# A change to a kernel

A Trainium2 kernel in raw Bass. Each change is traced through the code before it is run; then its result is given, and at the end why.

## The inputs

From the reference program:

~~~python
kernel_name = 'mk_cond_seq_d4_seqx_r4_98c09a'
~~~

The reference program's inputs, by name, type and shape:

~~~text
x: float32 [2, 1024, 256]
cond_1024: float32 [2, 256]
L0_cond_attention_weights: float32 [256, 16]
L0_cond_temperature: float32 [1, 1, 16]
L0_cond_values: float32 [256, 16, 64]
L0_cond_operator: float32 [1024, 256]
L0_cond_ff1: float32 [512, 256]
L0_cond_ff1_bias: float32 [1, 1, 256]
L0_cond_ff2: float32 [256, 256]
L0_cond_ff2_bias: float32 [1, 1, 256]
L0_cond_ln_gamma: float32 [256]
L0_cond_ln_beta: float32 [256]
L1_cond_norm1_w: float32 [256]
L1_cond_film1_w: float32 [256, 512]
L1_cond_film1_b: float32 [512]
L1_cond_q_w: float32 [256, 256]
L1_cond_q_b: float32 [256]
L1_cond_k_w: float32 [256, 256]
L1_cond_k_b: float32 [256]
L1_cond_v_w: float32 [256, 256]
L1_cond_v_b: float32 [256]
L1_cond_proj_w: float32 [256, 256]
L1_cond_proj_b: float32 [256]
L1_cond_norm2_w: float32 [256]
L1_cond_film2_w: float32 [256, 512]
L1_cond_film2_b: float32 [512]
L1_cond_mlp_w1: float32 [256, 1024]
L1_cond_mlp_b1: float32 [1024]
L1_cond_mlp_w2: float32 [1024, 256]
L1_cond_mlp_b2: float32 [256]
L2_cond_ln_g: float32 [256]
L2_cond_ln_b: float32 [256]
L2_cond_Wg: float32 [256, 256]
L2_cond_bg: float32 [256]
L2_cond_Wb: float32 [256, 256]
L2_cond_bb: float32 [256]
L2_cond_Wqkv: float32 [768, 256]
L2_cond_bqkv: float32 [768]
L2_cond_Wp: float32 [256, 256]
L2_cond_bp: float32 [256]
L2_cond_W1: float32 [1024, 256]
L2_cond_b1: float32 [1024]
L2_cond_W2: float32 [256, 1024]
L2_cond_b2: float32 [256]
L3_cond_W_ada: float32 [256, 256]
L3_cond_b_ada: float32 [256]
L3_cond_ln1_g: float32 [256]
L3_cond_ln1_b: float32 [256]
L3_cond_Wqkv: float32 [3072, 256]
L3_cond_qn_g: float32 [64]
L3_cond_qn_b: float32 [64]
L3_cond_kn_g: float32 [64]
L3_cond_kn_b: float32 [64]
L3_cond_Wout: float32 [256, 1024]
L3_cond_mlp_g: float32 [256]
L3_cond_mlp_b: float32 [256]
L3_cond_Wgate: float32 [8, 256]
L3_cond_fc1s: float32 [8, 1024, 256]
L3_cond_b1s: float32 [8, 1024]
L3_cond_fc2s: float32 [8, 256, 1024]
L3_cond_b2s: float32 [8, 256]
~~~

## The kernel

This version passes the check below. Parts that the changes do not touch are left out, as marked.

~~~python
from contextlib import ExitStack
import concourse.bass as bass
from concourse import mybir
F32 = mybir.dt.float32
BF16 = mybir.dt.bfloat16
F32R = mybir.dt.float32r
U32 = mybir.dt.uint32
ALU = mybir.AluOpType
ACT = mybir.ActivationFunctionType
AX = mybir.AxisListType
P = 128
B, S, D = 2, 1024, 256
T = B * S // P
TB = S // P
KF = D // P
C = 512
NC = B * S // C
TC = C // P
H = 16
PASSES = ((0, 0), (0, 1), (1, 0))
E = 8
CAP = B * S // E
CT = CAP // P
class Semaphores:
    def __init__(self, nc):
        self.nc, self.held = nc, []
# ... lines 27 to 35 left out
class Stage:
    def __init__(self, nc, sems, name):
        self.nc, self.sems, self.name, self.ctx = nc, sems, name, ExitStack()
# ... lines 39 to 43 left out
    def sb(self, name, shape, dt=F32):
        return self.ctx.enter_context(self.nc.sbuf_tensor(f"{self.name}_{name}", shape, dt))
    def ps(self, name, shape=(P, C), dt=F32):
# ... lines 47 to 51 left out
class Film:
    M = 2 * D // P
    def __init__(self, s, g, w, banks):
        self.g, self.w, self.banks, M = g, w, banks, self.M
        self.fw = [s.sb(f"film_w{i}", [P, KF, 2 * D]) for i in range(2)]
        self.fb = [s.sb(f"film_b{i}", [P, M]) for i in range(2)]
        self.nw = [s.sb(f"film_n{i}", [P, KF]) for i in range(2)]
        self.raw = s.sb("film_raw", [P, 2, M, B])
        self.loaded, self.summed, self.read, self.made = (s.sem(f"film_{n}") for n in ("loaded", "summed", "read", "made"))
    def sp_load(self, sp):
        w = self.w
        for kf in range(KF):
# ... lines 64 to 92 left out
class LaterGains:
    HD = 64
    def __init__(self, s, g, w2, w3, film, banks):
        self.g, self.w2, self.w3, self.film, self.banks = g, w2, w3, film, banks
        self.wgT, self.wbT, self.waT = (s.sb(f"later_{n}", [P, KF, D]) for n in ("wgT", "wbT", "waT"))
        self.condB = s.sb("later_condB", [P, KF, B, P])
        self.lg, self.lb, self.bg, self.bb, self.ba, self.l1b, self.l1g = (
            s.sb(f"later_{n}", [P, KF]) for n in ("lg", "lb", "bg", "bb", "ba", "l1b", "l1g"))
        self.rlg, self.rlb, self.rbg, self.rbb = (s.sb(f"later_{n}", [P, D]) for n in ("rlg", "rlb", "rbg", "rbb"))
        self.gm, self.bt = s.sb("later_gm", [P, KF, B]), s.sb("later_bt", [P, KF, B])
        self.rg = s.sb("later_rg", [P, B, D])
        self.sc = s.sb("later_silu", [P, KF, B])
        self.loaded, self.kept, self.spread, self.silus, self.cols, self.rows, self.step_, self.read = (
            s.sem(f"later_{n}") for n in ("loaded", "kept", "spread", "silu", "col_sums", "row_sums", "step", "read"))
        self.steps = 0
# ... lines 108 to 166 left out
            self.step(dve, dve.tensor_scalar(g["shift3"][:, k, :], colb[:, (2 * KF + k) * B:(2 * KF + k + 1) * B],
                                             self.ba[:, k:k + 1], self.l1b[:, k:k + 1], ALU.add, ALU.add))
        dve.tensor_copy(g["gain3"][:, :, :], self.l1g[:, :].unsqueeze(2).broadcast_to([P, KF, B])).then_inc(self.read, 1)
# ... lines 170 to 189 left out
class CentredWeights:
    HD = 64
    NQ = 3 * H * 64
    def __init__(self, s, g, w):
        self.g, self.w = g, w
        self.raw = s.sb("centre_raw", [P, self.NQ])
        self.tree, self.mean = s.sb("centre_tree", [P, 2 * H, self.HD // 2]), s.sb("centre_mean", [P, 2 * H])
        self.sums = 0
        self.loaded, self.kept, self.totals, self.means, self.centred, self.rounded, self.rest = (
            s.sem(f"centre_{n}") for n in ("loaded", "kept", "totals", "means", "centred", "rounded", "rest"))
# ... lines 200 to 211 left out
    def pool_centre(self, pool, k):
# ... lines 213 to 226 left out
        for i in range(3):
            at = slice(i * 2 * C, (i + 1) * 2 * C)
            hi, lo = (self.g[n][:, k * self.NQ + i * 2 * C:k * self.NQ + (i + 1) * 2 * C] for n in ("w3hi", "w3lo"))
# ... lines 230 to 232 left out
def layer0(nc, sems, g, x, w, w1, w2, w3, nt):
    EPS_ATT, EPS_LN = 1e-30, 1e-6
    FT = H * 64 // P
    with Stage(nc, sems, "l0") as s:
        X, xT = g["X"], g["xT"]
        aw = s.sb("aw", [P, KF, H])
        val = [s.sb(f"val_{n}", [P, KF, H * 64], F32R) for n in ("hi", "lo")]
        op = [s.sb(f"op_{n}", [P, FT, D], F32R) for n in ("hi", "lo")]
        ff1 = s.sb("ff1", [P, 2 * KF, D])
        ff1o = [s.sb(f"ff1o_{n}", [P, KF, D], F32R) for n in ("hi", "lo")]
# ... lines 243 to 248 left out
        cp = [s.sb(f"csum_{n}", [P, KF, C], F32R) for n in ("hi", "lo")]
# ... lines 250 to 257 left out
        ap = [s.sb(f"aT_{n}", [P, 3, C], F32R) for n in ("hi", "lo")]
        oT = s.sb("oT", [P, KF, C])
        oTp = [s.sb(f"oT_{n}", [P, KF, C], F32R) for n in ("hi", "lo")]
# ... lines 261 to 281 left out
        ident = g["ident"]
# ... lines 283 to 439 left out
        def _(pe):
# ... lines 441 to 450 left out
            def score(c):
# ... lines 452 to 546 left out
        def _(dve):
# ... lines 548 to 580 left out
            PIECES = 4
# ... lines 582 to 624 left out
            for c in range(NC):
# ... lines 626 to 660 left out
                for t in range(TC):
# ... lines 662 to 664 left out
                    to = X if c == NC - 1 else res
                    dve.tensor_tensor(to[:, tt, :], bank[4 + t // 2][:, (t % 2) * D:(t % 2 + 1) * D], res[:, tt, :],
                                      ALU.add).then_inc(f2d, 1)
class NormTurn:
    def __init__(self, s, X, gain, shift, ident, banks, eps, mean=True, bufs=2, name="norm"):
        self.X, self.gain, self.shift, self.ident, self.banks = X, gain, shift, ident, banks
        self.eps, self.mean, self.bufs = eps, mean, bufs
        self.st, self.mv = s.sb(f"{name}_st", [P, T, 6]), s.sb(f"{name}_mv", [P, T, 2])
        self.rstd, self.sq = s.sb(f"{name}_rstd", [P, T]), s.sb(f"{name}_sq", [P, T])
        self.xn = s.sb(f"{name}_xn", [P, 2 * TC, D])
        self.out = s.sb(f"{name}_out", [P, bufs, KF, C])
        self.chain, self.inverse, self.root = s.sem(f"{name}_chain"), s.sem(f"{name}_inverse"), s.sem(f"{name}_root")
        self.normed, self.turned, self.ready = s.sem(f"{name}_normed"), s.sem(f"{name}_turned"), s.sem(f"{name}_ready")
        self.steps = 0
# ... lines 679 to 721 left out
        for kf in range(KF):
# ... lines 723 to 728 left out
        for kf in range(KF):
# ... lines 730 to 734 left out
class CarriedNorm(NormTurn):
    FIRST, SMALL = slice(0, TC * D), 3840
    def __init__(self, sems, carry, X, eps, mean, name):
        self.X, self.eps, self.mean, self.bufs, self.steps = X, eps, mean, 2, 0
        at = self.SMALL
        self.xnA = carry[:, self.FIRST].rearrange("p (t d) -> p t d", d=D)
        self.st = carry[:, at:at + 6 * T].rearrange("p (t n) -> p t n", n=6)
        self.mv = carry[:, at + 6 * T:at + 8 * T].rearrange("p (t n) -> p t n", n=2)
        self.rstd, self.sq = carry[:, at + 8 * T:at + 9 * T], carry[:, at + 9 * T:at + 10 * T]
        self.chain, self.inverse, self.root, self.normed, self.turned, self.ready = (sems.sem(f"{name}_{n}") for n in (
            "chain", "inverse", "root", "normed", "turned", "ready"))
    def attach(self, s, gain, shift, ident, banks):
        self.gain, self.shift, self.ident, self.banks = gain, shift, ident, banks
# ... lines 748 to 757 left out
def layer1_qkv(nc, sems, g, w, norm):
    with Stage(nc, sems, "l1qkv") as s:
        full, vf = s.sb("qk", [P, 2 * KF, C]), s.sb("v", [P, TC, D])
        X = g["X"]
# ... lines 762 to 767 left out
        nt = norm.attach(s, g["gain"][:, 0], g["shift"][:, 0], g["ident"], bank[0:2])
        chain0, inverse0, root0, gained0, done0 = (s.sem(f"l0_{n}") for n in ("chain", "inverse", "root", "gained", "done"))
        loaded, scaled, qks, qkc, vs, vc, qkh, qkl, vh, vl = (s.sem(n) for n in (
            "loaded", "bias_scaled", "qk_sum", "qk_copied", "v_sum", "v_copied", "qk_hi", "qk_lo", "v_hi", "v_lo"))
# ... lines 772 to 884 left out
def layer1_attention(nc, sems, g, w, nt):
    with Stage(nc, sems, "l1att") as s:
        X, qp, kp, vp, ident = g["X"], g["qp"], g["kp"], g["vp"], g["ident"]
        wp, bp = s.sb("wp", [P, KF, D]), g["l1_bp"]
        prob = s.sb("prob", [P, 2, S])
        pT = [s.sb(f"pT_{n}", [P, 2, TB, C], F32R) for n in ("hi", "lo")]
        oT = g["l1_oT"]
        nmax, total, inv = (s.sb(n, [P, T]) for n in ("nmax", "total", "inv"))
        score = [s.ps(f"score{i}", (P, S)) for i in range(2)]
        ring = [s.ps(f"ring{i}") for i in range(2)]
        ob = [s.ps(f"out{i}") for i in range(KF)]
        (loaded, xbs, scores, maxes, exps, filled, his, emptied, outs, outc, inverse) = (s.sem(n) for n in (
            "loaded", "bias_added", "scores", "maxes", "exps", "ring_filled", "turned_hi", "ring_emptied", "out_sum",
            "out_copied", "inverse"))
# ... lines 899 to 1006 left out
        def _(act):
            def high(t):
                for half in range(2):
# ... lines 1010 to 1013 left out
                    act.activation(place(0, t, half), ring[use % 2][:, :].rearrange("p (k q) -> p k q", k=TC),
                                   ACT.Copy).then_inc(his, 1)
            for t in range(T + 1):
# ... lines 1017 to 1027 left out
                if t >= 1 and t % TC == 0:
# ... lines 1029 to 1031 left out
                    for m in range(KF):
                        act.wait_ge(outs, gr * KF + m + 1)
                        act.activation(oT[:, m, :], ob[m][:, :], ACT.Copy).then_inc(outc, 1)
def layer1_mlp(nc, sems, g, w, w2nd, norm, nxt):
    F = 4 * D // P
    with Stage(nc, sems, "l1mlp") as s:
        X = g["X"]
# ... lines 1039 to 1042 left out
        yp = [s.sb(f"y_{n}", [P, 2, F, C], F32R) for n in ("hi", "lo")]
        w1p = [s.sb(f"w1_{n}", [P, KF, 4 * D], F32R) for n in ("hi", "lo")]
        w2p = [s.sb(f"w2_{n}", [P, F, D], F32R) for n in ("hi", "lo")]
        xp = [s.sb(f"x_{n}", [P, 2, KF, C], F32R) for n in ("hi", "lo")]
        bank = [s.ps(f"bank{i}") for i in range(8)]
        nt = norm.attach(s, g["gain"][:, 1], g["shift"][:, 1], g["ident"], bank[0:2])
# ... lines 1049 to 1052 left out
        wloaded, loaded = [s.sem(f"w{i + 1}_loaded") for i in range(2)], s.sem("biases_loaded")
# ... lines 1054 to 1059 left out
        def _(sp):
# ... lines 1061 to 1065 left out
            for to, src in ((g["w2qkvT"], w2nd["WqkvT"]), (g["w2pT"], w2nd["WpT"])):
                sp.dma_start(to.rearrange("p (k n) -> p k n", k=KF), src.rearrange("(k p) n -> p k n", p=P)).then_inc(kept, 16)
# ... lines 1068 to 1071 left out
        def _(pool):
            pool.wait_ge(xhs, KF)
            for q, (src, hi, lo) in enumerate(quarters):
# ... lines 1075 to 1077 left out
                pool.tensor_tensor(lo, src, hi.bitcast(F32), ALU.subtract).then_inc(wls, 1)
            pool.wait_ge(loaded, 32)
            for c in range(NC):
# ... lines 1081 to 1084 left out
                for j in range(F):
                    n = c * F + j
                    pool.wait_ge(yhs, n + 1)
                    pool.tensor_tensor(yp[1][:, c % 2, j, :], y[:, n % 4, :], yp[0][:, c % 2, j, :].bitcast(F32),
                                       ALU.subtract).then_inc(yls, 1)
        @block.scalar
        def _(act):
            def high(quads):
                for q in quads:
                    src, hi, lo = quarters[q]
                    if q >= 2:
                        act.wait_ge(wloaded[q // 4], 16)
                    act.activation(hi, src, ACT.Copy).then_inc(whs, 1)
# ... lines 1098 to 1119 left out
        def _(pe):
            nt.pe_turn(pe, 0)
            def down(c):
# ... lines 1123 to 1154 left out
        def _(dve):
            def split(c):
# ... lines 1157 to 1161 left out
                for kf in range(KF):
                    dve.wait_ge(xhs, c * KF + kf + 1)
                    dve.tensor_tensor(xp[1][:, c % 2, kf, :], nt.out[:, c % 2, kf, :], xp[0][:, c % 2, kf, :].bitcast(F32),
                                      ALU.subtract).then_inc(xls, 1)
# ... lines 1166 to 1172 left out
            for q in range(2):
                src, hi, lo = quarters[q]
                dve.wait_ge(whs, q + 1)
                dve.tensor_tensor(lo, src, hi.bitcast(F32), ALU.subtract).then_inc(first_lo, 1)
            nt.dve_stats(dve, 3)
            split(0)
            for c in range(NC):
                for j in range(F):
# ... lines 1181 to 1188 left out
                    if j == 2 and c + 1 < NC:
                        split(c + 1)
# ... lines 1191 to 1193 left out
                    residual(c - 1)
            dve.wait_ge(downc, (NC - 1) * TC)
            nxt.dve_stats(dve, 2)
            dve.wait_ge(nt.turned, 3 * KF)
# ... lines 1198 to 1220 stand in the diff
        self.ob = [s.ps(f"out{i}") for i in range(2)]
        self.loaded = [s.sem(f"loaded{i}") for i in range(2)]
        self.vloaded = [s.sem(f"v_loaded{i}") for i in range(2)]
        self.stored = [s.sem(f"stored{i}") for i in range(2)]
        (self.scores, self.maxes, self.exps, self.invs, self.scaled, self.turned, self.emptied_d, self.emptied_a,
         self.outs, self.ocopied) = (s.sem(n) for n in (
             "scores", "maxes", "exps", "inverses", "scaled", "turned", "emptied_by_dve", "emptied_by_act",
             "out_sum", "out_copied"))
        self.q, self.k = parts
    def need(self, eng, sem, value):
        if value > 0:
            eng.wait_ge(sem, value)
    PREFETCH, ROUND = H + 4, 5 * TB
    def sp_program(self, sp):
        def load(n):
# ... lines 1236 to 1242 stand in the diff
            sp.dma_start(self.vs[:, n % 2, :, :],
                         self.V[b, :, :, at:at + self.hd].rearrange("k p c -> p k c")).then_inc(self.vloaded[n % 2], 16)
        def store(n):
# ... lines 1246 to 1252 stand in the diff
        for n in range(self.N + 2):
            if n + 1 < self.N:
                load(n + 1)
            if n >= 2:
# ... lines 1257 to 1259 left out
            if 0 <= n - self.PREFETCH < NC // B * self.side.LOADS:
                if n == self.PREFETCH:
                    for u in range(2):
                        sp.wait_ge(self.stored[u], 16 * H)
                self.side.sp_load(sp, *divmod(n - self.PREFETCH, self.side.LOADS))
        for u in range(2):
            sp.wait_ge(self.stored[u], 16 * self.N)
    def pe_program(self, pe):
        def score(g):
            n, t = divmod(g, TB)
            u = n % 2
# ... lines 1271 to 1281 stand in the diff
            self.need(pe, self.emptied_d, g)
            self.need(pe, self.emptied_a, g)
            for kk in range(TB):
                for half in range(2):
                    r = slice(half * P // 2, (half + 1) * P // 2)
                    mm = pe.transpose(self.ring[half][:, kk * P // 2:(kk + 1) * P // 2],
                                      self.prob[r, g % 4, kk * P:(kk + 1) * P], self.ident[r, r])
                    if kk == TB - 1:
                        mm.then_inc(self.turned, 1)
        def mix(n, kk):
            if kk == 0:
# ... lines 1293 to 1295 left out
                self.need(pe, self.ocopied, n - 1)
            for c in range(2):
                mm = pe.matmul(self.ob[n % 2][c * self.hd:(c + 1) * self.hd, :], self.vs[:, n % 2, kk, :],
# ... lines 1299 to 1301 left out
        for g in range(TB * self.N + self.LAG + TB):
            if g < TB * self.N:
                score(g)
# ... lines 1305 to 1310 left out
    def empty(self, eng, g, half):
        n, t = divmod(g, TB)
        eng.wait_ge(self.turned, 2 * g + half + 1)
        if t == 0:
            self.need(eng, self.outs, n - 1)
        at = t * P + half * P // 2
        dst = self.pT[:, n % 2, :, at:at + P // 2]
        src = self.ring[half][:, :].rearrange("p (k q) -> p k q", k=TB)
        if half == 0:
            eng.tensor_copy(dst, src).then_inc(self.emptied_d, 1)
        else:
            eng.activation(dst, src, ACT.Copy).then_inc(self.emptied_a, 1)
    def dve_program(self, dve):
        for g in range(TB * self.N + self.LAG):
            if g < TB * self.N:
                t = g % TB
                dve.wait_ge(self.scores, g + 1)
                self.need(dve, self.exps, g - 3)
                dve.tensor_reduce(self.nmax[:, t % 4:t % 4 + 1], self.score[t % 2][:, :], AX.X, ALU.max,
                                  negate=True).then_inc(self.maxes, 1)
            if 1 <= g <= TB * self.N:
                q = (g - 1) % 4
                dve.wait_ge(self.exps, g)
                self.need(dve, self.scaled, g - 4)
                dve.reciprocal(self.inv[:, q:q + 1], self.total[:, q:q + 1]).then_inc(self.invs, 1)
            if g >= self.LAG:
                self.empty(dve, g - self.LAG, 0)
# ... lines 1338 to 1345 stand in the diff
            if g < TB * self.N:
                q = g % 4
                act.wait_ge(self.maxes, g + 1)
                self.need(act, self.turned, 2 * (g - 3))
                self.need(act, self.invs, g - 3)
                act.activation(self.prob[:, q, :], self.score[g % 2][:, :], ACT.Exp, bias=self.nmax[:, q:q + 1],
                               accum_out=self.total[:, q:q + 1]).then_inc(self.exps, 1)
            n, k = divmod(g - 2 * TB, TB)
# ... lines 1354 to 1363 left out
def load_pair(sp, tiles, parts, m, hd, loaded):
    (K, Q), (q, k) = tiles, parts
    for h in range(2):
        n, r = 2 * m + h, 64 * h
        sp.dma_start(Q[r:r + 2 * hd, :].bitcast(F32), q[n, :, :, :].rearrange("p d s -> (p d) s")).then_inc(loaded, 16)
        sp.dma_start(K[r + hd:r + 3 * hd, :].bitcast(F32), k[n, :, :, :].rearrange("p d s -> (p d) s")).then_inc(loaded, 16)
        sp.dma_start(Q[r + 2 * hd:r + 3 * hd, :].bitcast(F32), q[n, 0, :, :]).then_inc(loaded, 16)
        sp.dma_start(K[r:r + hd, :].bitcast(F32), k[n, 0, :, :]).then_inc(loaded, 16)
class NarrowPairs:
# ... lines 1373 to 1376 left out
    LOADS = 8
    STORES = 5
    SPLIT = 48
    def __init__(self, s, parts, V, out, ident, hd, vscale, tiles, pending):
        self.V, (self.out, self.sums), self.hd, self.vscale = V, out, hd, vscale
        self.mw = 32
        (self.K, self.Q), self.pending = tiles, pending
        self.Q = self.Q + [s.sb("Q3", [P, S], F32R)]
        self.vs = s.sb("vs", [P, self.SLOTS, 2, TB, self.mw])
        self.pT = s.sb("pT", [P, 4, 2, S])
        self.osb = s.sb("osb", [P, 2, C])
        self.nm = s.sb("nm", [P, 2, 2 * TB])
        self.parts_nm = s.sb("nm_parts", [P, 4 * TB], F32R)
        self.shift = s.sb("shift", [P, 4 * TB])
        self.rowb = [s.ps(f"rowb{i}", (P, S)) for i in range(2)]
        self.score = [s.ps(f"score{i}") for i in range(3)]
        self.ob = s.ps("out")
        self.loaded = [s.sem(f"loaded{i}") for i in range(self.SLOTS)]
        self.stored = [s.sem(f"stored{i}") for i in range(2)]
        (self.constants, self.staged, self.rowsums, self.maxes, self.high, self.split, self.turned, self.shifted,
         self.scores, self.exps, self.mixed, self.ocopied) = (s.sem(n) for n in (
             "v_constants", "v_staged", "row_scores", "maxima", "maxima_hi", "maxima_lo", "maxima_turned",
             "shift_in_stack", "scores", "exps", "mixed", "out_copied"))
        self.q, self.k = parts
    def need(self, eng, sem, value):
        if value > 0:
            eng.wait_ge(sem, value)
# ... lines 1404 to 1408 left out
    def sp_program(self, sp):
        hd = self.hd
# ... lines 1411 to 1414 left out
        def store(m):
            o = m % 2
            sp.wait_ge(self.ocopied, m + 1)
            for h in range(2):
                for c in range(2):
                    r = self.mw * (2 * h + c)
                    sp.dma_start(self.out[2 * m + h, :, c * C:(c + 1) * C], self.osb[r:r + hd, o, :]).then_inc(self.stored[o], 16)
            sp.dma_start(self.sums[2 * m:2 * m + 2, :].rearrange("a (c w) -> (a c) w", w=C),
                         self.osb[hd:P:self.mw, o, :]).then_inc(self.stored[o], 16)
# ... lines 1424 to 1431 left out
        for sem, value in self.pending:
            sp.wait_ge(sem, value)
        self.side.sp_load(sp, 0)
        for m in self.TURNS:
# ... lines 1436 to 1446 left out
            if m == self.N - 3:
                sp.wait_ge(self.staged, self.N)
                for u in range(2):
                    sp.wait_ge(self.stored[u], 16 * self.STORES * self.N // 4)
# ... lines 1451 to 1454 left out
        for u in range(2):
            sp.wait_ge(self.stored[u], 16 * self.STORES * self.N // 2)
    def pe_program(self, pe):
# ... lines 1458 to 1476 left out
        def score(m, k, h, c):
# ... lines 1478 to 1482 left out
            pe.matmul(self.score[v % 3][:, :], self.K[u][r:r + self.SPLIT + 2, k * P:(k + 1) * P],
                      self.Q[u][r:r + self.SPLIT + 2, c * C:(c + 1) * C], start=True, stop=True).then_inc(self.scores, 1)
# ... lines 1485 to 1515 left out
    def dve_program(self, dve):
        for m in self.TURNS:
            for k in range(TB):
# ... lines 1519 to 1528 left out
                if tr == TB - 1:
# ... lines 1530 to 1532 left out
                    parts = self.parts_nm[:, :].rearrange("p (h a t) -> p h a t", h=2, a=2)
                    dve.tensor_copy(parts[:, :, 0, :], nm).then_inc(self.high, 1)
                    dve.wait_ge(self.high, mr + 1)
                    dve.tensor_tensor(parts[:, :, 1, :], nm, parts[:, :, 0, :].bitcast(F32), ALU.subtract).then_inc(self.split, 1)
                    dve.wait_ge(self.split, mr + 1)
# ... lines 1538 to 1541 left out
    def act_program(self, act):
        def ocopy(m):
            act.wait_ge(self.mixed, TB * (m + 1))
            self.need(act, self.stored[m % 2], 16 * self.STORES * (m // 2))
            act.activation(self.osb[:, m % 2, :], self.ob[:, :], ACT.Copy).then_inc(self.ocopied, 1)
# ... lines 1547 to 1574 left out
def layer2_qkv(nc, sems, g, w, norm):
    HD = D // H
    with Stage(nc, sems, "l2qkv") as s:
        X, V, wT = g["X"], g["V2"], g["w2qkvT"]
# ... lines 1579 to 1581 left out
        hi, lo = s.sb("hi", [P, 2, 4, C], F32R), s.sb("lo", [P, 2, 4, C], F32R)
        ones, early = s.sem("k_ones"), s.sem("first_pairs")
        bank = [s.ps(f"bank{i}") for i in range(8)]
        nt = norm.attach(s, g["gain2"], g["shift2"], g["ident"], bank[0:2])
        sums, fulls, his, los, stored, vs, vc = (s.sem(n) for n in (
# ... lines 1587 to 1657 left out
        def _(dve):
# ... lines 1659 to 1661 left out
            def split(c):
# ... lines 1663 to 1680 left out
def heads_stage(nc, sems, g, name, form, parts, V, out, hd, vscale, side, tiles, pending, first=None):
    with Stage(nc, sems, name) as s:
        heads = form(s, parts, V, out, g["ident"], hd, vscale, tiles, pending)
# ... lines 1684 to 1700 left out
class HeadsToTokens:
    J = H * 64 // P
    PIECES, LOADS = J * D // C, 4
    def __init__(self, sems, g, out):
        self.out, self.raw, self.wT = out, g["o3T"], g["w3oT"]
        self.parts = [g["w3o_hi"], g["w3o_lo"]]
        self.loaded = [sems.sem(f"l3o_loaded{c}") for c in range(NC)]
        self.high, self.split = sems.sem("l3o_weights_hi"), sems.sem("l3o_weights_lo")
# ... lines 1709 to 1713 left out
    def pool_split(self, pool, i):
        at = slice(i * C, (i + 1) * C)
        pool.tensor_copy(self.parts[0][:, at], self.wT[:, at]).then_inc(self.high, 1)
        pool.wait_ge(self.high, i + 1)
        pool.tensor_tensor(self.parts[1][:, at], self.wT[:, at], self.parts[0][:, at].bitcast(F32), ALU.subtract).then_inc(self.split, 1)
def project_out(nc, sems, g, name, o):
    J, W = o.J, 32
    with Stage(nc, sems, name) as s:
        X, ident = g["X"], g["ident"]
        parts = [s.sb(f"oT_{n}", [P, 2, J, C], F32R) for n in ("hi", "lo")]
# ... lines 1724 to 1726 left out
        tb = [s.ps(f"turned{kf}") for kf in range(KF)]
# ... lines 1728 to 1744 left out
        def _(act):
            def copy(c):
                for kf in range(KF):
# ... lines 1748 to 1750 left out
                    act.activation(xT[:, c % 2, kf, :], tb[kf][:, :], ACT.Copy).then_inc(xcopied, 1)
            for c in range(NC):
                act.wait_ge(o.loaded[c], 16 * o.LOADS)
                if c >= 2:
                    act.wait_ge(sums, (c - 1) * 2)
                for j in range(J):
                    act.activation(parts[0][:, c % 2, j, :], o.raw[:, c % 2, j, :], ACT.Copy).then_inc(his, 1)
# ... lines 1758 to 1761 left out
        def _(pe):
# ... lines 1763 to 1775 left out
            pe.wait_ge(o.split, o.PIECES)
# ... lines 1777 to 1802 left out
        def _(dve):
            def low(c):
                for j in range(J):
# ... lines 1806 to 1808 left out
                    dve.tensor_tensor(parts[1][:, c % 2, j, :], o.raw[:, c % 2, j, :], parts[0][:, c % 2, j, :].bitcast(F32),
                                      ALU.subtract).then_inc(los, 1)
# ... lines 1811 to 1824 left out
class ResultsL2:
    HD, J = D // H, KF
    SB = H * S // P
    def __init__(self, sems, g, out, w):
        (self.out, self.total), self.g, self.w = out, g, w
        V = g["V2"]
        early = V[:, 0:H, :, :].rearrange("p n t d -> p (n t d)")
        late = g["w2qkvT"]
        self.oT = [[early[:, i * C:(i + 1) * C] for i in range(4)],
                   [late[:, i * C:(i + 1) * C] for i in range(3)] + [g["l2_oT"][:, :]]]
        self.inv = V[:, H:2 * H, :, :].rearrange("p n t d -> p (n t d)").rearrange("p (c j w) -> p c j w", c=NC // B, j=self.J)
        self.bl, self.xbs = sems.sem("l2o_bias_loaded"), sems.sem("l2o_bias_added")
        self.sl, self.inverted, self.kept = ([sems.sem(f"l2o_{n}{b}") for b in range(B)] for n in ("sums", "inverted", "inverses_kept"))
        self.loaded, self.inv_loaded = ([sems.sem(f"l2o_{n}{c}") for c in range(NC)] for n in ("loaded", "inverses_loaded"))
        self.divided = sems.sem("l2o_divided")
# ... lines 1840 to 1846 left out
    def pool_bias(self, pool):
        X = self.g["X"]
# ... lines 1849 to 1861 left out
    def sp_inverses(self, sp, b):
# ... lines 1863 to 1865 left out
        for c in range(b * NC // B, (b + 1) * NC // B):
            if b == 1:
                sp.wait_ge(self.divided, NC // B * self.J)
            n, at = P // self.HD, c * C % S
            for j in range(self.J):
                src = self.g["inverses"][b * H + j * n:b * H + (j + 1) * n, at:at + C]
                sp.dma_start(self.inv[:, c % (NC // B), j, :],
                             src.unsqueeze(1).broadcast_to([n, self.HD, C])).then_inc(self.inv_loaded[c], 16)
    def dve_divide(self, dve, c):
        dve.wait_ge(self.loaded[c], 16 * self.J)
        dve.wait_ge(self.inv_loaded[c], 16 * self.J)
        for j in range(self.J):
# ... lines 1878 to 1887 stand in the diff
        if c >= self.bufs:
# ... lines 1889 to 1903 stand in the diff
    HD, W = 64, H * 64
    OUT, LATER = {1: 2, 5: 3}, {2: 1, 6: 2, 10: 3}
    J, wo, eps = o.J, g["w2pT"], 1e-5
    with Stage(nc, sems, "l3qkv") as s:
# ... lines 1908 to 1914 stand in the diff
        vsb, sq = [s.sb("v", [P, W])[:, :], spare[:, 2 * W:3 * W]], spare[:, 0:2 * W]
        xn = s.sb("xn", [P, 2 * W])
        ss, rstd = s.sb("ss", [P, 2, 2 * H]), s.sb("rstd", [P, 2, 2 * H])
        st2, mv2, rstd2 = s.sb("l2_st", [P, T, 6]), s.sb("l2_mv", [P, T, 2]), s.sb("l2_rstd", [P, T])
        heps = s.sb("head_eps", [P, 1])
        full = s.sb("full", [P, 2, W])
        early = s.sem("first_head")
        (sums, copied, squared, vs, vc, ch, inverse, root, normed, turned, fulls, his, los) = (s.sem(n) for n in (
            "qk_sum", "qk_copied", "squared", "v_sum", "v_copied", "chain", "inverse", "root", "normed", "turned",
            "full", "hi", "lo"))
        outs, added, ln2, inverse2, root2, scaled2, shifted2, done2, epsd = (s.sem(f"l2_{n}") for n in (
            "product", "added", "chain", "inverse", "root", "scaled", "shifted", "done", "head_eps"))
        stored, vstored = [s.sem(f"stored{i}") for i in range(2)], [s.sem(f"v_stored{i}") for i in range(2)]
        block = s.block()
        @block.sync
        def _(sp):
            o.sp_results(sp, 1)
            o.sp_inverses(sp, 1)
            for tt in range(T):
# ... lines 1934 to 1936 left out
                for i in range(2):
                    for part, src, made in ((0, hi, his), (1, lo, los)):
                        sp.wait_ge(made, 2 * tt + i + 1)
                        sp.dma_start(g["q3k3"][i][part, b * H:(b + 1) * H, :, at:at + P].rearrange("(j a) d s -> (a d) j s", a=2),
                                     src[:, i, :].bitcast(F32).rearrange("p (j s) -> p j s", j=8)).then_inc(stored[i], 16)
                if tt == TB:
# ... lines 1943 to 1950 stand in the diff
                n = 2 * tt + i
                pe.wait_ge(normed, tt + 1)
                if n >= 1:
                    pe.wait_ge(fulls, n)
                for j in range(8):
                    for h in range(2):
                        r = slice(h * P // 2, (h + 1) * P // 2)
                        mm = pe.transpose(tb[:, h * C + j * P // 2:h * C + (j + 1) * P // 2],
                                          xn[r, i * W + j * P:i * W + (j + 1) * P], ident[r, r])
# ... lines 1960 to 1969 left out
            out(0, sumb[0])
            out(1, sumb[1])
            nt.pe_turn(pe, 0)
            pe.wait_ge(added, TC)
            for tt in range(T):
                c, t = divmod(tt, TC)
                if t == 0:
                    nt.wait_split(pe, c)
                for j in range(6):
                    i, half = divmod(j, 2)
                    if tt == 0 and j == 2:
                        pe.wait_ge(added, 2 * TC)
                    if tt >= 1 and half == 0:
                        if i < 2:
                            pe.wait_ge(squared, (tt - 1) * 2 + i + 1)
                        else:
# ... lines 1986 to 1992 stand in the diff
                        mm.then_inc(sums if i < 2 else vs, 1)
                    if j == 0 and tt in LATER:
                        pe.wait_ge(fulls, 2 * (tt - 1))
                        nt.pe_turn(pe, LATER[tt])
                    if j == 1 and tt in OUT:
                        pe.wait_ge(vc, tt)
                        out(OUT[tt], sumb[2])
# ... lines 2000 to 2010 left out
        def _(act):
            def root_l2(c):
                cs = slice(c * TC, (c + 1) * TC)
# ... lines 2014 to 2019 left out
            def round_hi(tt, i):
                act.wait_ge(fulls, 2 * tt + i + 1)
                if tt >= 1:
                    act.wait_ge(stored[i], tt * 32)
                act.activation(hi[:, i, :], full[:, i, :], ACT.Copy).then_inc(his, 1)
            for tt in range(T):
# ... lines 2026 to 2031 left out
                for i in range(2):
                    act.wait_ge(sums, tt * 2 + i + 1)
                    act.activation(qk[:, tt % 2, i * W:(i + 1) * W], sumb[i][:, :], ACT.Copy).then_inc(copied, 1)
                    if tt >= 1 and i == 0:
                        act.wait_ge(inverse, tt)
                    act.activation(sq[:, i * W:(i + 1) * W], sumb[i][:, :], ACT.Square).then_inc(squared, 1)
# ... lines 2038 to 2044 left out
                act.activation(vsb[tt % 2], sumb[2][:, :], ACT.Copy).then_inc(vc, 1)
# ... lines 2046 to 2048 left out
                act.activation(rstd[:, tt % 2, :], ss[:, tt % 2, :], ACT.Sqrt, bias=heps[:, 0:1], scale=1.0 / HD).then_inc(root, 1)
# ... lines 2050 to 2061 left out
        def _(dve):
# ... lines 2063 to 2093 left out
            def centre(c):
                if c >= 2:
                    dve.wait_ge(nt.turned, (c - 1) * KF)
                for t in range(TC):
                    tt = c * TC + t
                    dve.scalar_tensor_tensor(nt.xn[:, c % 2 * TC + t, :], X[:, tt, :], mv2[:, tt, 0:1],
                                             g["rgain2"][:, tt // TB, :], ALU.subtract, ALU.mult).then_inc(scaled2, 1)
# ... lines 2101 to 2124 left out
            for tt in range(T):
# ... lines 2126 to 2129 left out
                dve.tensor_reduce(ss[:, u, :], sq[:, :].rearrange("p (n d) -> p n d", d=HD), AX.X, ALU.add).then_inc(inverse, 1)
# ... lines 2131 to 2134 left out
                dve.tensor_tensor(xn[:, :].rearrange("p (n d) -> p n d", d=HD),
                                  qk[:, u, :].rearrange("p (n d) -> p n d", d=HD),
                                  rstd[:, u, :].unsqueeze(2).broadcast_to([P, 2 * H, HD]), ALU.mult).then_inc(normed, 1)
# ... lines 2138 to 2158 left out
        def _(pool):
# ... lines 2160 to 2166 left out
            for tt in range(T):
                if tt - 1 in OUT:
                    shift(OUT[tt - 1])
                for i in range(2):
                    if tt >= 1:
                        pool.wait_ge(stored[i], tt * 32)
                    pool.wait_ge(his, 2 * tt + i + 1)
                    pool.tensor_tensor(lo[:, i, :], full[:, i, :], hi[:, i, :].bitcast(F32), ALU.subtract).then_inc(los, 1)
class ExpertWeights:
    F = 4 * D // P
    QW = 4
    def __init__(self, nc, sems, sb, w):
        self.w = w
        F = self.F
        self.n1, self.n2 = sb("moe_n1", [P, 2, KF * 4 * D]), sb("moe_n2", [P, 2, F * D])
        self.w1T = [sb(f"moe_w1T_{n}", [P, 2, KF * 4 * D], F32R) for n in ("hi", "lo")]
        self.w2T = [sb(f"moe_w2T_{n}", [P, 2, F * D], F32R) for n in ("hi", "lo")]
        self.loaded = [[sems.sem(f"moe_w{m + 1}_loaded{i}") for i in range(2)] for m in range(2)]
        self.high = [sems.sem(f"moe_w{m + 1}_hi") for m in range(2)]
        self.split = [sems.sem(f"moe_w{m + 1}_lo") for m in range(2)]
    def load(self, sp, e, m):
        if e >= 2:
            sp.wait_ge(self.split[m], (e - 1) * self.QW)
        dst, src = ((self.n1, "fc1T"), (self.n2, "fc2T"))[m]
        to = dst[:, e % 2, :].rearrange("p (k n) -> p k n", n=self.w[src].shape[2])
        sp.dma_start(to, self.w[src][e, :, :].rearrange("(k p) n -> p k n", p=P)).then_inc(self.loaded[m][e % 2], 16)
    def round_high(self, act, e, m, q):
        if q == 0:
            act.wait_ge(self.loaded[m][e % 2], 16 * (e // 2 + 1))
        act.activation(self.place(0, e, m, q), self.raw(e, m, q), ACT.Copy).then_inc(self.high[m], 1)
# ... lines 2197 to 2206 left out
def layer3_experts(nc, sems, g, w, out, ew):
    VALS = 6
# ... lines 2209 to 2213 left out
    with Stage(nc, sems, "choose") as s:
        X, ident = g["X"], g["ident"]
# ... lines 2216 to 2227 left out
        cnt, off, need = s.sb("cnt", [P, 2]), s.sb("off", [P, 4]), s.sb("need", [P, 1])
# ... lines 2229 to 2238 left out
        part = s.sb("part", [P, 2, CT, VALS])
# ... lines 2240 to 2250 left out
        gp = [s.sb(f"gT_{n}", [P, 2, KF, CAP], F32R) for n in ("hi", "lo")]
        res = spare[:, 1, :].rearrange("p (u h d) -> p u h d", u=2, h=CT)
        yp = [s.sb(f"y_{n}", [P, 2, F, CAP], F32R) for n in ("hi", "lo")]
        tb, db = bank[0], bank[1]
# ... lines 2255 to 2350 left out
        def _(pe):
# ... lines 2352 to 2383 left out
            def up(e):
# ... lines 2385 to 2404 left out
            def down(e):
# ... lines 2406 to 2468 left out
        def _(dve):
# ... lines 2470 to 2476 left out
            dve.tensor_tensor(lg[:, :, :], lv, mx[:, :].unsqueeze(2).broadcast_to([P, T, E]), ALU.subtract).then_inc(exped, 1)
# ... lines 2478 to 2539 left out
            def mark(e):
                at = posT[:, e * T:(e + 1) * T].unsqueeze(2).broadcast_to([P, T, VALS])
                for half, op in ((0, ALU.is_lt), (1, ALU.is_ge)):
                    dve.scalar_tensor_tensor(valh[:, e, :, half, :], at, float(P), val[:, e, :, :], op, ALU.mult).then_inc(halved, 1)
# ... lines 2544 to 2547 left out
            def indices(e):
                p_ = part[:, e % 2, :, :]
# ... lines 2550 to 2552 left out
                dve.tensor_tensor(idx[:, e, :], p_[:, :, 0], p_[:, :, 1], ALU.add).then_inc(indexed, 1)
# ... lines 2554 to 2558 left out
            def tokens(e):
                for kf in range(KF):
# ... lines 2561 to 2564 left out
                    dve.tensor_tensor(gp[1][:, e % 2, kf, :], gT[:, e % 2, kf, :], gp[0][:, e % 2, kf, :].bitcast(F32),
                                      ALU.subtract).then_inc(gls, 1)
# ... lines 2567 to 2610 left out
def build(nc, d, out):
# ... lines 2612 to 2617 left out
    with ExitStack() as always:
        def sb(ctx, name, shape, dt=F32):
            g[name] = ctx.enter_context(nc.sbuf_tensor(name, shape, dt))
        g = {}
        sb(always, "X", [P, T, D])
        sb(always, "ident", [P, P])
# ... lines 2624 to 2626 left out
        for name, shape in (("mlpg", [P, KF]), ("mlpb", [P, KF]), ("headln", [P, 4]), ("gain2", [P, KF, B]),
                            ("shift2", [P, KF, B]), ("gain3", [P, KF, B]), ("shift3", [P, KF, B]), ("wgateT", [P, KF * E]),
                            ("cgate", [P, E, CT])):
# ... lines 2630 to 2639 left out
        with ExitStack() as layer2:
# ... lines 2641 to 2658 left out
            with Semaphores(nc) as sems, ExitStack() as c:
                with ExitStack() as c2:
                    for name, shape in (("qp", [P, KF, B * S]), ("kp", [P, KF, B * S]), ("vp", [P, T, D])):
                        g[name] = [c2.enter_context(nc.sbuf_tensor(f"l1_{name}_{n}", shape, F32R)) for n in ("hi", "lo")]
                    layer1_qkv(nc, sems, g, w[1], norm1)
                    layer1_attention(nc, sems, g, w[1], norm2)
                layer1_mlp(nc, sems, g, w[1], w[2], norm2, norm3)
            with ExitStack() as weights3:
# ... lines 2667 to 2672 stand in the diff
                        sb(qkv3, "w3lo", [P, KF * 3 * H * 64], F32R)
                        with ExitStack() as c:
                            sb(c, "V2", [P, B * H, TB, D // H])
                            with ExitStack() as pairs:
                                for n in ("l2K0", "l2K1", "l2Q0", "l2Q1"):
                                    sb(pairs, n, [P, S], F32R)
                                g["l2K"] = [g["l2K0"], g["l2K1"], g["q3first"][:, 0, :], g["q3first"][:, 1, :]]
                                g["l2Q"] = [g["l2Q0"], g["l2Q1"], g["k3first"][:, :, :].rearrange("p a c -> p (a c)")]
# ... lines 2681 to 2683 left out
                                            lambda s: CentredWeights(s, g, w[3]), (g["l2K"], g["l2Q"]), g["l2_pending"], first)
                            layer3_qkv(nc, sems, g, w[3], first)
                    for name, shape, dt in (("o3T", [P, 2, H * 64 // P, C], F32), ("w3o_hi", [P, H * 64 // P * D], F32R),
                                            ("w3o_lo", [P, H * 64 // P * D], F32R)):
# ... lines 2688 to 2694 stand in the diff
                ew = ExpertWeights(nc, sems, lambda n, shape, dt=F32: c1.enter_context(nc.sbuf_tensor(n, shape, dt)), w[3])
                layer3_experts(nc, sems, g, w[3], rows_out, ew)
def kernel(**inputs):
    import numpy as np
# ... lines 2699 to 2704 left out
    for name in names:
        a = np.ascontiguousarray(np.swapaxes(inputs[name], -1, -2) if name in turned else inputs[name])
        arrays[f"in_{name}"] = a
        d[name] = nc.dram_tensor(f"in_{name}", a.shape, mybir.dt.from_np(a.dtype), kind="ExternalInput").ap()
# ... lines 2709 to 2712 left out
~~~

## The check

Each version is built for the chip and then run in the instruction-level simulator with its race detector on. The run must end, and the outputs must be finite and agree with the reference within bounds. A version can fail by a data race, a semaphore race, a deadlock, NaN or inf, wrong values, a read of memory that it has not written, or a refusal by the build. The simulator fills memory that was never written with NaN and refuses most reads of bytes that still belong to an earlier tile. The race detector takes semaphore waits and drains, with what follows from them, as order. Queue order serves between TensorE's matmuls and transposes, except in the row-tile case below; on another engine it does not order a compute instruction's write after an earlier compute instruction's read, whatever the distance. It also counts as data races, when nothing orders them, two engines on one PSUM bank and 32-partition quadrant, reads included; two matmuls from different row tiles of one tiling mode into one bank and quadrant; and two Pool instructions in which different Q7 cores both read or both write the same 16 partitions, the cores being counted from each operand's start partition. A wait on an engine's compute instruction covers its earlier compute instructions. Most reads of SBUF or PSUM bytes last written under another tensor's name are refused, padding included.

## Change 1, to the kernel above

~~~diff
--- before.py
+++ after.py
@@ -1198,23 +1198,30 @@
             nxt.dve_norm(dve, 0)
             residual(NC - 1)
 def load_head_part(sp, tiles, parts, n, part, hd, loaded):
-    (K, Q), (q, k) = tiles, parts
-    p_, c = divmod(part, 2)
-    r = slice(c * hd, (c + 1) * hd)
-    sp.dma_start(Q[r, p_, :].bitcast(F32), q[p_, n, :, :]).then_inc(loaded, 16)
-    sp.dma_start(K[r, p_, :].bitcast(F32), k[p_, n, :, c * C:(c + 1) * C]).then_inc(loaded, 16)
+    (K, KL, Q), (q, k) = tiles, parts
+    up, down = slice(0, hd), slice(hd, 2 * hd)
+    if part < 2:
+        r = (up, down)[part]
+        sp.dma_start(Q[r, 0, :].bitcast(F32), q[part, n, :, :]).then_inc(loaded, 16)
+        sp.dma_start(K[r, :, :].rearrange("p a c -> p (a c)").bitcast(F32), k[0, n, :, :]).then_inc(loaded, 16)
+    elif part == 2:
+        sp.dma_start(Q[down, 1, :].bitcast(F32), q[0, n, :, :]).then_inc(loaded, 16)
+    else:
+        for c, r in enumerate((up, down)):
+            sp.dma_start(KL[r, :].bitcast(F32), k[1, n, :, c * C:(c + 1) * C]).then_inc(loaded, 16)
 class Heads:
     LAG = 3
     N = B * H
-    LOADS = 8
+    LOADS = 7
     def __init__(self, s, parts, V, out, ident, hd, vscale, tiles, pending):
         self.V, self.out, self.ident, self.hd, self.vscale = V, out, ident, hd, vscale
         self.pending = pending
-        self.K, self.Q = ([t, s.sb(n, shape, F32R)] for t, n, shape in zip(tiles, "KQ", ([P, 2, C], [P, 2, S])))
         self.vs = s.sb("vs", [P, 2, TB, hd])
         self.prob = s.sb("prob", [P, 4, S])
         self.pT = s.sb("pT", [P, 2, TB, S])
-        self.osb = s.sb("osb", [P, 2, C])
+        self.K, self.KL, self.Q = ([t, s.sb(n, shape, F32R)] for t, n, shape in zip(
+            tiles, ("K", "KL", "Q"), ([P, 2, C], [P, C], [P, 2, S])))
+        self.osb = s.sb("osb", [P, C])
         self.nmax, self.total, self.inv = (s.sb(n, [P, 4]) for n in ("nmax", "total", "inv"))
         self.score = [s.ps(f"score{i}", (P, S)) for i in range(2)]
         self.ring = [s.ps(f"ring{i}") for i in range(2)]
@@ -1236,7 +1243,7 @@
             u = n % 2
             self.need(sp, self.scores, TB * (n - 1))
             for part in range(4):
-                load_head_part(sp, (self.K[u], self.Q[u]), (self.q, self.k), n, part, self.hd, self.loaded[u])
+                load_head_part(sp, (self.K[u], self.KL[u], self.Q[u]), (self.q, self.k), n, part, self.hd, self.loaded[u])
         def load_v(n):
             b, at = n // H, n % H * self.hd
             self.need(sp, self.outs, n - 1)
@@ -1246,7 +1253,7 @@
             sp.wait_ge(self.ocopied, n + 1)
             for c in range(2):
                 sp.dma_start(self.out[n, :, c * C:(c + 1) * C],
-                             self.osb[c * self.hd:(c + 1) * self.hd, n % 2, :]).then_inc(self.stored[n % 2], 16)
+                             self.osb[c * self.hd:(c + 1) * self.hd, :]).then_inc(self.stored[n % 2], 16)
         load_v(0)
         for sem, value in self.pending:
             sp.wait_ge(sem, value)
@@ -1271,11 +1278,13 @@
             if t == 0:
                 self.need(pe, self.loaded[u], (n // 2 + u) * 16 * self.LOADS)
             self.need(pe, self.exps, g - 1)
-            for i, (x, y) in enumerate(PASSES):
-                for c in range(2):
-                    r = slice(c * self.hd, (c + 1) * self.hd)
-                    mm = pe.matmul(self.score[t % 2][:, c * C:(c + 1) * C], self.Q[u][r, x, t * P:(t + 1) * P],
-                                   self.K[u][r, y, :], start=i == 0, stop=i == 2)
+            for c in range(2):
+                pe.matmul(self.score[t % 2][:, c * C:(c + 1) * C], self.Q[u][:, 0, t * P:(t + 1) * P],
+                          self.K[u][:, c, :], start=True, stop=False)
+            for c in range(2):
+                r = slice(c * self.hd, (c + 1) * self.hd)
+                mm = pe.matmul(self.score[t % 2][:, c * C:(c + 1) * C], self.Q[u][r, c, t * P:(t + 1) * P],
+                               self.KL[u][r, :], start=False, stop=True)
             mm.then_inc(self.scores, 1)
         def turn(g):
             pe.wait_ge(self.scaled, g + 1)
@@ -1338,8 +1347,8 @@
     def act_program(self, act):
         def ocopy(n):
             act.wait_ge(self.outs, n + 1)
-            self.need(act, self.stored[n % 2], 32 * (n // 2))
-            act.activation(self.osb[:, n % 2, :], self.ob[n % 2][:, :], ACT.Copy).then_inc(self.ocopied, 1)
+            self.need(act, self.stored[(n + 1) % 2], 32 * ((n + 1) // 2))
+            act.activation(self.osb[:, :], self.ob[n % 2][:, :], ACT.Copy).then_inc(self.ocopied, 1)
         for g in range(TB * self.N + self.LAG + 2 * TB):
             if self.LAG <= g < TB * self.N + self.LAG:
                 self.empty(act, g - self.LAG, 1)
@@ -1878,10 +1887,11 @@
             o = self.piece(c, j)
             dve.tensor_tensor(o, o, self.inv[:, c % (NC // B), j, :], ALU.mult).then_inc(self.divided, 1)
 class NormTurnParts(NormTurn):
-    def __init__(self, *args, **kw):
+    def __init__(self, first_low, *args, **kw):
         super().__init__(*args, **kw)
         s, name = args[0], kw.get("name", "norm")
-        self.parts = [s.sb(f"{name}_{n}", [P, self.bufs, KF, C], F32R) for n in ("hi", "lo")]
+        self.hi, lo = s.sb(f"{name}_hi", [P, self.bufs, KF, C], F32R), s.sb(f"{name}_lo", [P, self.bufs * KF - 1, C], F32R)
+        self.lo = [[first_low[:, :] if n == 0 else lo[:, n - 1, :] for n in range(u * KF, (u + 1) * KF)] for u in range(self.bufs)]
         self.written, self.split = s.sem(f"{name}_written"), s.sem(f"{name}_split")
     def act_scale(self, act, c):
         b = c * C // S
@@ -1889,15 +1899,17 @@
             act.wait_ge(self.split, (c - self.bufs + 1) * KF)
         for kf in range(KF):
             act.wait_ge(self.turned, c * KF + kf + 1)
-            for to, sem in ((self.out[:, c % self.bufs, kf, :], self.written), (self.parts[0][:, c % self.bufs, kf, :], self.ready)):
+            for to, sem in ((self.out[:, c % self.bufs, kf, :], self.written), (self.hi[:, c % self.bufs, kf, :], self.ready)):
                 act.activation(to, self.banks[kf][:, :], ACT.Identity, bias=self.shift[:, kf, b:b + 1],
                                scale=self.gain[:, kf, b:b + 1]).then_inc(sem, 1)
     def dve_split(self, dve, c):
         for kf in range(KF):
             dve.wait_ge(self.written, c * KF + kf + 1)
             dve.wait_ge(self.ready, c * KF + kf + 1)
-            dve.tensor_tensor(self.parts[1][:, c % self.bufs, kf, :], self.out[:, c % self.bufs, kf, :],
-                              self.parts[0][:, c % self.bufs, kf, :].bitcast(F32), ALU.subtract).then_inc(self.split, 1)
+            dve.tensor_tensor(self.lo[c % self.bufs][kf], self.out[:, c % self.bufs, kf, :],
+                              self.hi[:, c % self.bufs, kf, :].bitcast(F32), ALU.subtract).then_inc(self.split, 1)
+    def part(self, x, c, kf):
+        return self.lo[c % self.bufs][kf] if x else self.hi[:, c % self.bufs, kf, :]
     def wait_split(self, eng, c):
         eng.wait_ge(self.split, (c + 1) * KF)
 def layer3_qkv(nc, sems, g, w, o):
@@ -1908,7 +1920,7 @@
         X, wp, ident = g["X"], (g["w3hi"], g["w3lo"]), g["ident"]
         tb = s.ps("turns", (P, W))
         sumb = [s.ps(f"{n}_sum", (P, W)) for n in ("q", "k", "v")]
-        nt = NormTurnParts(s, X, g["gain3"], g["shift3"], ident, [tb[:, kf * C:(kf + 1) * C] for kf in range(KF)], 1e-5)
+        nt = NormTurnParts(g["k3lo"], s, X, g["gain3"], g["shift3"], ident, [tb[:, kf * C:(kf + 1) * C] for kf in range(KF)], 1e-5)
         qk = s.sb("qk", [P, 2, 2 * W])
         hi, lo = s.sb("hi", [P, 2, W], F32R), s.sb("lo", [P, 2, W], F32R)
         spare = g["V2"][:, :, :, :].rearrange("p n t d -> p (n t d)")
@@ -1943,8 +1955,8 @@
                     for i in range(2):
                         sp.wait_ge(stored[i], TB * 32)
                 if TB < tt <= TB + 4:
-                    load_head_part(sp, (g["k3first"], g["q3first"]), g["q3k3"], 0, tt - TB - 1, HD, early)
-            sp.wait_ge(early, 8 * 16)
+                    load_head_part(sp, (g["k3first"], g["k3lo"], g["q3first"]), g["q3k3"], 0, tt - TB - 1, HD, early)
+            sp.wait_ge(early, 7 * 16)
         @block.tensor
         def _(pe):
             def turn(tt, i):
@@ -1986,7 +1998,7 @@
                             pe.wait_ge(vc, tt)
                     for kf in range(KF):
                         for p_, (x, y) in enumerate(PASSES):
-                            mm = pe.matmul(sumb[i][:, half * C:(half + 1) * C], nt.parts[x][:, c % 2, kf, t * P:(t + 1) * P],
+                            mm = pe.matmul(sumb[i][:, half * C:(half + 1) * C], nt.part(x, c, kf)[:, t * P:(t + 1) * P],
                                            wp[y][:, (kf * 6 + j) * C:(kf * 6 + j + 1) * C],
                                            start=kf == 0 and p_ == 0, stop=kf == KF - 1 and p_ == 2)
                     if half:
@@ -2667,6 +2679,7 @@
                 sb(weights3, "w3oT", [P, H * 64 // P * D])
                 sb(weights3, "k3first", [P, 2, C], F32R)
                 sb(weights3, "q3first", [P, 2, S], F32R)
+                sb(weights3, "k3lo", [P, C], F32R)
                 with Semaphores(nc) as sems:
                     with ExitStack() as qkv3:
                         sb(qkv3, "w3hi", [P, KF * 3 * H * 64], F32R)
@@ -2688,7 +2701,7 @@
                         sb(weights3, name, shape, dt)
                     o = HeadsToTokens(sems, g, o3)
                     heads_stage(nc, sems, g, "l3h", Heads, g["q3k3"], g["v3"], o3, 64, 1.0, lambda s: o,
-                                (g["k3first"], g["q3first"]), g["l3_pending"])
+                                (g["k3first"], g["k3lo"], g["q3first"]), g["l3_pending"])
                     project_out(nc, sems, g, "l3o", o)
         with Semaphores(nc) as sems:
             with ExitStack() as c1:
~~~

### Trace

1. The hunks in order.
 - `load_head_part`: seven DMAs per head in place of eight, a new tile KL, K duplicated over both partition halves.
 - `Heads`: `LOADS` 7, a third tile list, `osb` cut to `[P, C]`.
 - `load` and `store`: pass KL, read the single `osb`.
 - `score`: four matmuls instead of six, two of them over 128 rows.
 - `ocopy`: waits on the other `stored` semaphore.
 - `NormTurnParts`: `parts` becomes `hi` plus a list `lo` whose first slot is `k3lo`.
 - `layer3_qkv`: passes `k3lo`, loads it as KL, waits for `7 * 16`, uses `nt.part`.
 - `build`: allocates `k3lo` in `weights3` and passes three tiles.

2. Loads per head. Part 0 issues Q[0:64, 0] and K[0:64]. Part 1 issues Q[64:128, 0] and K[64:128]. Part 2 issues Q[64:128, 1]. Part 3 issues KL[0:64] and KL[64:128]. That is 2+2+1+2 = 7, matching `LOADS = 7` and `7 * 16`. Shapes: `K[r, :, :]` rearranged is 64 by 1024 and `k[0, n, :, :]` is 64 by 1024; the KL slices are 64 by 512. All agree.

3. Does the new sum equal the old three passes? The first matmul contracts 128 rows: qhi over khi, plus qlo over khi, since both halves of K hold khi. The second for c=0 uses `Q[u][0:64, 0]`, which is qhi, with klo of columns 0 to 511. For c=1 it uses `Q[u][64:128, 1]`, which is qhi from part 2, with klo of columns 512 to 1023. The result is hi·hi + lo·hi + hi·lo for each half. Only Q[0:64, 1] is unwritten, and nothing printed reads it: the 128-row operand indexes slot 0.

4. PSUM in `score`. The tile `(P, S)` is 4096 bytes, so c=0 and c=1 lie in different banks. Each bank gets one `start=True` and then one accumulating write, so no second start clears bits of an open group. Do two row tiles meet in a bank? Rows 0 to 63 write only the c=0 bank and rows 64 to 127 only the c=1 bank, at every t. The 128-row matmul is another tiling mode, and it precedes the half-row one on the same queue. The Trainium skill on TensorE says matmuls start and complete in program order, and the check names only row tiles of one mode as colliding. Whether its detector treats a full-height matmul followed by a 64-row one at row 64 as crossing row tiles is not spelt out; by the stated rule it does not. A small doubt remains. The increment on the last matmul covers the earlier ones.

5. Reuse of K, KL and Q. `load(n)` needs `scores >= TB * (n - 1)`, so heads 0 to n-2 are scored before slot n%2 is overwritten, KL included. Head 1 waits `(0 + 1) * 112`, head 2 waits `1 * 112` on slot 0, head 31 waits `16 * 112`. Head 0 was loaded in the previous stage, so slot 0 starts at zero. Each later load on a slot follows a score, which itself waited for the full count, so no partial increments fill a wait.

6. Single `osb`. `ocopy(n)` waits `stored[(n + 1) % 2] >= 32 * ((n + 1) // 2)`. For n=0 the value is 0. For n=1 it is `stored[0] >= 32`, head 0. For n=2 it is `stored[1] >= 32`, head 1. For n=31 it is `stored[0] >= 512`, heads 0, 2 to 30. So head n-1 has left `osb` before the overwrite, and each store waits `ocopied >= n + 1`. Store n+1 cannot be issued before `ocopy(n + 1)`, so no later increment can meet the wait.

7. Can the tighter wait hang? Store n-1 is issued by iteration n+1 at the earliest reading of `if n >= 2`, after `load(n + 2)`, which wants `scores >= TB * (n + 1)`. In `act_program` the offset `g - 2 * TB` places the copy of head n at about g = 8(n+2). By then the exps of heads n and n+1 are done, hence their scores. `load_v(m)` waits `outs >= m - 1`; `mix` of head n needs only `ocopied >= n - 1`. None of these wants `ocopy(n)`. At n=20 the wait `16 * H` covers heads 0 to 15, whose stores are already issued. The left-out store lines do not change in the diff. No cycle appears.

8. `NormTurnParts`. With bufs=2 and KF=2 the slots are n=0 to 3; n=0 is `k3lo` and n=1, 2, 3 map to `lo[:, 0..2]`, which has `2*2-1 = 3` slots. `part(x, c, kf)` yields `[P, C]`, sliced to 128 columns as before. `args[0]` is still s. DVE writes `k3lo` for c=0 and c=2 before `wait_split` lets TensorE read. The rewrite for c=2 follows `turned`, and `LATER` puts turn 2 at tt=6, after chunk 0's tiles 0 to 3 in the TensorE queue.

9. Riskiest sharing: `k3lo` is overwritten by the early KL load while TensorE may still read it. Part 3 goes at tt = TB + 4 = 12. Chunk 2 covers tiles 8 to 11; chunk 3 uses slots 2 and 3. Before that load SP has waited `los` and `his` at `2 * 12 + i + 1`. Those need `fulls` of tile 12, hence its transposes, hence `normed` 13, hence the ACT work after `sums` of tile 12. These matmuls stand after tile 11's V matmuls, the last readers. The chain closes the write-after-read, and the DVE writer precedes those readers.

10. Source of the early load. The head-0 rows of q3k3 for batch 0 must have landed. The `stored[i]` wait at `TB * 32` could be fed by tile 8's own stores, but `round_hi` waits `stored[i] >= tt * 32` before rounding tile 8, and SP waits `his` first. Closed.

11. Names, legality and space. `k3lo` is written by DVE and by DMA under its own name, and the l3h stage reads it through that name with all 128 partitions loaded. K, KL and Q of slot 1 are filled before the first score. Operands are F32R in SBUF, with DMA bitcasts to F32 as before. Space: l3qkv changes by zero (+2 KiB `k3lo`, -2 KiB `lo`), l3h by +2 KiB (two KL tiles, half of `osb`), the layer 2 stages and `project_out` by +2 KiB. The totals cannot be formed from the printed lines, and the growth is small.

12. Weighing: every count, slot and ordering traced here agrees. The riskiest access is the early DMA into `k3lo`, closed by the `los` wait of tile 12. Remaining doubts are the 2 KiB in the layer 2 stages and the mixing of 128-row and 64-row matmuls in one bank. The forecast is that the version passes.

Verdict before the run: it passes the check (chance of passing: 83 in 100).

### Result

The version failed with a data race.

~~~text
RaceCondition: Single-core race (core 0)
WRITE(l3h_prob) without proper synchronization with prior op READ(V2) that updates l3qkv_v_stored1 to 128, but this WRITE only waited on l3qkv_v_stored1 >= 112. The prior op is SDMA packets on HWDGE queue of SP (qSPDynamicHW) engines 0,1,2,3,4,5,6,7,8,9,10,11,12,13,14,15 (#542 on engine 0).
Prior Instruction I-10713 :  SP DMACopy wait:S[l3qkv_v_copied]>=16 out=[dt.float32@l3_v_set+1966080:[[1024, 128], [1, 1024]]] in=[dt.float32@V2_set+2048:[[4096, 128], [1, 1024]]] queue=qSPDynamicHW mode=Copy oob_is_err=True cce_op=AluOpType.bypass single_packet=False ant_dge_precooked=True  update:S[l3qkv_v_stored1]+=16
Current Instruction I-22312 : ACT Activation wait:S[l3h_maxes]>=2 out=[dt.float32@l3h_prob_set+1024:[[4096, 128], [1, 1024]], dt.float32@l3h_total_set+1:[[4, 128], [1, 1]]] in=[dt.float32@l3h_score1_set:[[1024, 128], [1, 1024]], dt.float32@l3h_nmax_set+1:[[4, 128], [1, 1]], 1, 0] func=ActivationFunctionType.Exp  update:S[l3h_exps]++1
~~~

## Trying a fix

ACT's `Exp` write of `prob[:, 1, :]` has seen `l3qkv_v_stored1` only at 112; the last store from `V2+2048`, raising it to 128, may still read. Change 1 moved `self.K`/`self.Q` behind `pT`. By allocation order (48 KiB of `w3hi`/`w3lo` before V2, likewise before `l3h`), `vs` now takes V2's first 4 KiB and `prob` starts at 4 KiB, putting its row 1 exactly on `vsb[1]` at 8-12 KiB. Head 0 scores without any `loaded` wait, so nothing passes SP's `self.pending` waits on. A repair must put a tile loaded after those waits there: Q at 4-12 KiB. Restoring K, KL and Q in front would start `pT` at 34 KiB, laying head 0's half over `hi`, stored from about 62.6 KiB.

~~~diff
--- before.py
+++ after.py
@@ -1218,8 +1218,9 @@
         self.pending = pending
         self.vs = s.sb("vs", [P, 2, TB, hd])
+        self.Q = [tiles[2], s.sb("Q", [P, 2, S], F32R)]
         self.prob = s.sb("prob", [P, 4, S])
         self.pT = s.sb("pT", [P, 2, TB, S])
-        self.K, self.KL, self.Q = ([t, s.sb(n, shape, F32R)] for t, n, shape in zip(
-            tiles, ("K", "KL", "Q"), ([P, 2, C], [P, C], [P, 2, S])))
+        self.K, self.KL = ([t, s.sb(n, shape, F32R)] for t, n, shape in zip(
+            tiles, ("K", "KL"), ([P, 2, C], [P, C])))
         self.osb = s.sb("osb", [P, C])
         self.nmax, self.total, self.inv = (s.sb(n, [P, 4]) for n in ("nmax", "total", "inv"))
~~~

`vs` stays at 0-4 KiB, Q takes 4-12, `prob` 12-28 and `pT` 28-92. Only `load(1)`, after the pending waits, writes V2's stored bytes. Head 1's `pT` half, 60-92 KiB, covers `hi`, `lo` and `v`, and its scores wait for that load. The space total is unchanged. The risks are an unseen entry missing from `g["l3_pending"]`, or a later race in `osb` or the mixed row heights that the first message hid. Chance of passing: 85 in 100.

The patched version passed the check.

The run confirms that Q between `vs` and `prob` removes the race and that the layout still fits; the patched version was not run on a chip. It cures the fault with no added wait and keeps the seven loads and four matmuls. The addresses assume that freed bytes are reused in allocation order; the contents of `g["l3_pending"]` rest on left-out lines. "Only `load(1)`" is false: each odd head's load rewrites Q's slot 1; `load(1)` is the first. "A repair must" is too strict: a wait covering the last V store before ACT's first write to those bytes would also remove the race.

## Why change 1 failed

The deciding rule is the check's: an engine's write over bytes that an earlier SP DMA reads must be ordered after that DMA's completion, by its own wait or by what follows from other waits. The Trainium skill on DMA agrees that only the full semaphore count shows that a transfer has finished.

Before the change, slot 1 of K and Q filled the first 12 KiB of the stage, written only by SP behind `self.pending`, and `prob` started at 16 KiB, past V2. A chip could store wrong V values; not run.

The trace in hindsight. Step 1 dropped the deciding edit: it lists "a third tile list, `osb` cut to `[P, C]`" but not that the line creating `self.K` and `self.Q` moved from before `self.vs` to after `self.pT`. Step 11 then treated allocation as a size question ("l3h by +2 KiB") and never asked whose old bytes each tile inherits. Its "filled before the first score" holds only for head 1's first score; head 0's scores wait for no load of this stage.

Step 5 held the other half: "Head 0 was loaded in the previous stage, so slot 0 starts at zero." It used this for counts, without noting that head 0's Exps therefore run outside `for sem, value in self.pending`. With `spare` a view of `g["V2"]`, the printed line `vsb, sq = [s.sb("v", [P, W])[:, :], spare[:, 2 * W:3 * W]], spare[:, 0:2 * W]` puts the odd V tiles in V2. The V store itself is left out, but its `v_stored` semaphores are printed. If the stage reuses the freed bytes in order, the printed shapes give the overlap before the run.

Steps 9 and 12 therefore called the wrong sharing the riskiest: `prob` over V2 was never looked at, and the `k3lo` accesses pass unchanged in the patched version. Step 4's doubt about 128-row and 64-row matmuls was needless for this check, since the patched version keeps them. The semaphore counts in steps 2, 5 and 6 recount correctly.

To carry over. When a change reorders allocations in a stage that reuses an earlier stage's bytes, lay out the new addresses and check, for each tile, that its writes are ordered after every earlier access to those bytes.
